# A change to a kernel

A Trainium2 kernel in raw Bass. Each change is traced through the code before it is run; then its result is given, and at the end why.

## The inputs

From the reference program:

~~~python
kernel_name = 'mk_dlrm_tower_d1_rec_r8_a6b819'
~~~

The reference program's inputs, by name, type and shape:

~~~text
dense_ctx: float32 [1024, 16]
ids: int32 [1024, 32]
tbl_0: float32 [1000, 32]
tbl_1: float32 [12500, 32]
tbl_2: float32 [1000, 32]
tbl_3: float32 [1000, 32]
tbl_4: float32 [12500, 32]
tbl_5: float32 [1000, 32]
tbl_6: float32 [12500, 32]
tbl_7: float32 [12500, 32]
tbl_8: float32 [12500, 32]
tbl_9: float32 [12500, 32]
tbl_10: float32 [1250, 32]
tbl_11: float32 [1000, 32]
tbl_12: float32 [125000, 32]
tbl_13: float32 [1250, 32]
tbl_14: float32 [125000, 32]
tbl_15: float32 [1000, 32]
tbl_16: float32 [125000, 32]
tbl_17: float32 [1250, 32]
tbl_18: float32 [1250, 32]
tbl_19: float32 [1000, 32]
tbl_20: float32 [1250, 32]
tbl_21: float32 [1250, 32]
tbl_22: float32 [1250, 32]
tbl_23: float32 [12500, 32]
tbl_24: float32 [1250, 32]
tbl_25: float32 [1250, 32]
tbl_26: float32 [125000, 32]
tbl_27: float32 [125000, 32]
tbl_28: float32 [1000, 32]
tbl_29: float32 [1000, 32]
tbl_30: float32 [1000, 32]
tbl_31: float32 [12500, 32]
W_top1: float32 [272, 512]
b_top1: float32 [512]
W_top2: float32 [512, 256]
b_top2: float32 [256]
W_top3: float32 [256, 1]
L0_rec_filter_0: float32 [1, 1024, 128]
L0_rec_filter_1: float32 [1, 4096, 128]
~~~

## The kernel

This version passes the check below. Parts that the changes do not touch are left out, as marked.

~~~python
import concourse.bass as bass
from concourse import mybir
from contextlib import ExitStack
F32 = mybir.dt.float32
F32R = mybir.dt.float32r
I32 = mybir.dt.int32
ALU = mybir.AluOpType
ACT = mybir.ActivationFunctionType
B, F, D = 1024, 32, 32
N = 128
P = 128
BT = B // P
DG = 4
TPB = D // DG
T = BT * TPB
C = DG * P
CHUNKS = 4
HG = C // N
GROUPS = F // HG
HALF = GROUPS // 2
A_BANKS, D_BANKS = 2, 3
FIRST_BANK = 2
PAIRS = DG * HALF
Z0_AT, HI0_AT, LO0_AT = 14, 0, 0
Z_AT, HI_AT, LO_AT = (1, 4, 7), (3, 6, 9), (3, 6, 9)
L1_AT = {3: (0,), 5: (1,), 8: (2,), 11: (3, 4)}
P_AT, P_LO_AT, SUM1_AT, BASE_AT, SUM2_AT = 12, 12, 13, 13, 10
FOUR = 4
SQUARES_TILE, SQUARES_AT = FOUR - 2, 15
FOLD1_AT, FOLD2_AT = (2, 5), (2, 5)
TURN_TILE, TURN_AT, TURN_OUT_AT = TPB - 3, (0, 11), (1, 12)
KEEP_AT = (2, 5, 8, 10)
GATHERED_FIRST = 46
EARLY = 22
ROLLED_BY_ACT = ((0, 0), (0, 4))
ROLLED_BY_DVE = ((0, 1), (0, 2), (0, 3), (1, 0), (1, 1), (1, 2), (1, 3), (1, 4))
POOL_OPS = 3 * DG + 2
SPLIT_HIGH_AT = {(T - 6, 14): (0,), (T - 5, 14): (1,), (T - 4, 14): (2,), (T - 3, 14): (3,), (T - 2, 14): (4, 5),
                 (T - 2, 15): (6,), (T - 1, 0): (7,), (T - 1, 2): (8,), (T - 1, 3): (9,), (T - 1, 5): (10,),
                 (T - 1, 7): (11,)}
SPLIT_LOW_AT = {(T - 6, 15): (0,), (T - 5, 15): (1,), (T - 4, 15): (2,), (T - 3, 15): (3,), (T - 1, 1): (4,),
                (T - 1, 6): (5,), (T - 1, 9): (6,)}
SPLIT_LOW_NEEDS = (1, 2, 3, 4, 7, 11, 12)
WEIGHTS_WITH = T - 5
FEATURES2_AT = 12
H1, H2, DENSE = 512, 256, 16
TOWER_STEPS = H1 // P + H2 // P + 1
HALF_B = 512
def build_cin_tower(nc, dense_t, ids, tables, w0_pairs, w0_swapped, w0_last, w1, wt1, bt1, wt2, bt2, wt3, out):
    ctx = ExitStack()
    with ctx:
        def sb(name, shape, dt=F32):
            return ctx.enter_context(nc.sbuf_tensor(name, shape, dt))
        def sem(name):
            return ctx.enter_context(nc.semaphore(name))
        x_rows = nc.dram_tensor("x_rows", (F + F // 2, T * C), F32, kind="Internal").ap()
        w1h = sb("w1h", [P, F, N], F32R)
# ... lines 58 to 67 left out
        x_four = sb("x_four", [FOUR * F, C])
        sq_hi = sb("sq_hi", [FOUR * F, C], F32R)
        sq_lo = sb("sq_lo", [FOUR * F, C], F32R)
# ... lines 71 to 80 left out
        sum1 = sb("sum1", [P, 2 * C])
        zeros = sb("zeros", [P, C])
        sum2 = sb("sum2", [P, DG * N])
        fold1 = sb("fold1", [P, C // 2])
        fold2 = sb("fold2", [P, DG * N // 2])
        feat1 = sb("feat1", [P, BT, P])
        feat2_rows = sb("feat2_rows", [P, BT, N])
# ... lines 88 to 95 left out
        flat = "p a b -> p (a b)"
# ... lines 97 to 113 left out
        d_bank = [ctx.enter_context(nc.psum_tensor(f"d_bank{i}", [P, HG, N], F32)) for i in range(D_BANKS)]
        a_bank = [ctx.enter_context(nc.psum_tensor(f"a_bank{i}", [P, HG, N], F32)) for i in range(A_BANKS)]
        l1_bank = ctx.enter_context(nc.psum_tensor("l1_bank", [P, C], F32))
        x_bank = ctx.enter_context(nc.psum_tensor("x_bank", [P, C], F32))
        z_bank = ctx.enter_context(nc.psum_tensor("z_bank", [P, C], F32))
        whole_banks = [*(bank_[:, :, :].rearrange(flat) for bank_ in (*d_bank, *a_bank)),
                       l1_bank[:, :], x_bank[:, :], z_bank[:, :]]
        first_turn = (z_bank[:, :], l1_bank[:, :])
        early = [bank_[:, :, :].rearrange(flat) for bank_ in (a_bank[0], d_bank[0], a_bank[1], d_bank[1])]
        spread_bank = (early, [x_bank[:, :], *early[1:]])
        tower_bank = (early[2], z_bank[:, :], x_bank[:, :], early[0])
        def product_place(t, k):
            if t == 0:
                return spread_bank[0][k]
            if t == 1:
                return xb[:, 1, k + 1, :]
            return x_bank[:, :] if k == CHUNKS - 1 else z_bank[:, :]
        def rolled(t, c):
            return xb[:, t, c, :] if c else rolled_base[:, t, :]
# ... lines 133 to 138 left out
        def early_fields(c):
            if c == 0:
                return (slice(0, EARLY),)
            first = CHUNKS * (c - 1) + 1
            return slice(0, EARLY - first - 3), slice(F - first, F)
        def late_fields(c):
            if c == 0:
                return slice(EARLY, F)
            first = CHUNKS * (c - 1) + 1
            return slice(EARLY - first - 3, F - first)
# ... lines 149 to 154 left out
        gathered = [sem("gathered0"), sem("gathered1")]
# ... lines 156 to 172 left out
        base_in_sbuf = sem("base_in_sbuf")
        turned = sem("turned")
        turned_out = sem("turned_out")
        e_ready = sem("e_ready")
        base_in_psum = sem("base_in_psum")
        z_ready = sem("z_ready")
        z_hi_ready = sem("z_hi_ready")
        z_lo_ready = sem("z_lo_ready")
        squared = sem("squared")
        stack_ready = sem("stack_ready")
        four_squared = sem("four_squared")
        four_split = sem("four_split")
# ... lines 185 to 187 left out
        p_lo_ready = sem("p_lo_ready")
        d_done = sem("d_done")
        a_done = sem("a_done")
        sum1_cleared = sem("sum1_cleared")
        sum1_added = sem("sum1_added")
        d_added = sem("d_added")
        a_scaled = sem("a_scaled")
        pool_summed = sem("pool_summed")
        combined = sem("combined")
        rows_folded = sem("rows_folded")
        cols_folded = sem("cols_folded")
# ... lines 199 to 205 left out
        tower_out = sem("tower_out")
        def wait(eng, semaphore, value):
            if value > 0:
                eng.wait_ge(semaphore, value)
        def group_no(t, at):
            return PAIRS * t + at
        def a_no(t, at):
            return group_no(t, at) % A_BANKS
        def d_no(t, at):
            return (group_no(t, at) + FIRST_BANK) % D_BANKS
        def pool_steps(t, k):
            return POOL_OPS * t + k
        def all_gathered(b):
            return 16 * (F * (b // 2 + 1) - (0 if b % 2 else EARLY))
        def turns_in(t):
            return t % TPB == TURN_TILE and t // TPB + 1 < BT
        def squares_in(t):
            if t == 0:
                return 0
            return (t + 2) // FOUR if t % FOUR == SQUARES_TILE and t + 2 < T else None
        def kept(t):
            return len(KEEP_AT) * t // TPB + 1
        def loads_of(t):
            return 80 * (t // 2)
        block = ctx.enter_context(nc.Block())
        @block.sync
        def _(sp):
# ... lines 233 to 241 left out
            def write_x_rows(b):
                sp.wait_ge(turned_out, 2 * b + 2)
                for q in range(4):
                    for row, fields in ((0, F), (F, F // 2)):
# ... lines 246 to 319 left out
            def add(out_, in0, in1):
                nc.gpsimd.tensor_tensor(out_, in0, in1, ALU.add).then_inc(pool_summed, 1)
            def tile(t):
                for j in range(DG):
                    ring = HALF * (j % 2)
                    at = 3 * j
                    for half in range(2):
                        pool.wait_ge(d_added, group_no(t, HALF * j + 2 * half + 2))
                        if half == 0:
                            wait(pool, pool_summed, pool_steps(t, at))
                        add(pair[:, half, :], mixed[:, ring + 2 * half, :], mixed[:, ring + 2 * half + 1, :])
                    pool.wait_ge(pool_summed, pool_steps(t, at + 2))
                    add(a_sum[:, j, :], pair[:, 0, :], pair[:, 1, :])
                    if GATHERED_FIRST + DG * t + j < BT * F:
                        gather(GATHERED_FIRST + DG * t + j)
                pool.wait_ge(pool_summed, pool_steps(t, 3 * DG))
                add(a_sum[:, :, 0:2 * N], a_sum[:, :, 0:2 * N], a_sum[:, :, 2 * N:4 * N])
                pool.wait_ge(pool_summed, pool_steps(t, 3 * DG + 1))
                wait(pool, combined, t - 1)
                add(a_part[:, t % 2, :, :], a_sum[:, :, 0:N], a_sum[:, :, N:2 * N])
# ... lines 340 to 344 left out
        def _(act):
# ... lines 346 to 355 left out
            def turn_out(b, half, turn):
                wait(act, x_rows_out, 128 * b)
                act.wait_ge(turned, 2 * b + half + 1)
                nc.scalar.activation(x_t[:, half * DG:(half + 1) * DG, :].rearrange("p g b -> p (g b)"),
                                     turn, ACT.Copy).then_inc(turned_out, 1)
            def keep_scalars(b, piece):
                act.wait_ge(gathered[b % 2], all_gathered(b))
                pieces = len(KEEP_AT)
                tiles, rows = TPB // pieces, D // pieces
                at = (b % 2) * TPB + piece * tiles
                ring = e_ring[:, at:at + tiles, :].rearrange("p g (j f) -> p (g j) f", f=F)
                nc.scalar.activation(ring, landing[b % 2][:, 0:F, piece * rows:(piece + 1) * rows].rearrange(
                    "p f d -> p d f"), ACT.Copy).then_inc(e_ready, 1)
            def layer1_out(t):
                act.wait_ge(l1_done, t + 1)
                nc.scalar.activation(p_hi[:, t % 2, :], l1_bank[:, :], ACT.Relu).then_inc(p_ready, 1)
            def base(t):
                act.wait_ge(loaded[t % 2], loads_of(t))
                act.wait_ge(z_lo_ready, CHUNKS * t)
                if turns_in(t - 2):
                    act.wait_ge(turned_out, 2 * ((t - 2) // TPB + 2))
                nc.scalar.activation(x_bank[:, :], xb[:, t % 2, 0, :], ACT.Copy).then_inc(base_in_psum, 1)
            def high_part(t, k):
                act.wait_ge(z_ready, CHUNKS * t + k + 1)
                wait(act, l1_done, t)
                nc.scalar.activation(z_hi[:, k, :], product_place(t, k), ACT.Copy).then_inc(z_hi_ready, 1)
            def square_four(n, t):
                act.wait_ge(four_in, 16 * (n + 1))
                act.wait_ge(sum1_added, t + 1 if t == 0 else t + 2)
                nc.scalar.activation(l1_bank[:, :], x_four[:, :], ACT.Square).then_inc(four_squared, 1)
                if n > 0:
                    act.wait_ge(stacked[0], 48 * (FOUR * n // 2 - 1))
                    act.wait_ge(stacked[1], 48 * (FOUR * n // 2))
                nc.scalar.activation(sq_hi[:, :], x_four[:, :], ACT.Square).then_inc(four_squared, 1)
            def square_first(step):
                if step == 0:
                    act.wait_ge(base_in_sbuf, 1)
                    nc.scalar.activation(x_bank[F:2 * F, :], xb[F:2 * F, 0, 0, :], ACT.Square).then_inc(squared, 1)
                else:
                    nc.scalar.activation(z_stack[:, 0, :], xb[0:3 * F, 0, 0, :], ACT.Square).then_inc(squared, 1)
            def relu_layer2(t):
                act.wait_ge(pool_summed, pool_steps(t, POOL_OPS))
                act.wait_ge(z_lo_ready, CHUNKS * (t + 3) - 1 if t + 2 < T else CHUNKS * T)
                nc.scalar.activation(z_bank[:, :], a_part[:, t % 2, :, :].rearrange(flat), ACT.Relu).then_inc(relued, 1)
            def tile(t):
                act.wait_ge(e_ready, kept(t))
                for at in range(PAIRS):
                    j, g, n = at // HALF, at % HALF, group_no(t, at)
                    act.wait_ge(a_done, n + 1)
                    wait(act, d_added, n + 1 - 2 * HALF)
                    for h in range(HG):
                        field = j * F + 2 * HG * g + h
                        last = nc.scalar.activation(scaled[:, at % (2 * HALF), h * N:(h + 1) * N],
                                                    a_bank[a_no(t, at)][:, h, :], ACT.Copy,
                                                    scale=e_ring[:, t % (2 * TPB), field:field + 1])
                    last.then_inc(a_scaled, 1)
                    if t == 0 and at in KEEP_AT[1:]:
                        keep_scalars(0, KEEP_AT.index(at))
                    if turns_in(t) and at == TURN_OUT_AT[0]:
                        turn_out(t // TPB + 1, 0, l1_bank[:, :])
                    if turns_in(t) and at == TURN_OUT_AT[1]:
                        turn_out(t // TPB + 1, 1, x_bank[:, :])
                    if t // TPB + 1 < BT and t % TPB == TURN_TILE + 1 and at in KEEP_AT:
                        keep_scalars(t // TPB + 1, KEEP_AT.index(at))
                    if t + 1 < T:
                        if at == HI0_AT and t > 0:
                            high_part(t + 1, 0)
                        if at in HI_AT:
                            high_part(t + 1, HI_AT.index(at) + 1)
                        if at == P_AT:
                            layer1_out(t + 1)
                    if at == SUM2_AT and t > 0:
                        relu_layer2(t - 1)
                    if t + 2 < T and at == BASE_AT:
                        base(t + 2)
                    if squares_in(t) is not None and at == (1 if t == 0 else SQUARES_AT):
                        square_four(squares_in(t), t)
                    for k in SPLIT_HIGH_AT.get((t, at), ()):
                        split_high(k)
                    if t + 1 == T and at == FEATURES2_AT - 2:
                        features2_high(0)
            def split_high(k):
# ... lines 438 to 445 left out
                if k == 11:
                    act.wait_ge(cols_folded, BT)
                dst, src = (
                    (wt1h[:, 0, :], wt1_sb[:, 0, :]),
# ... lines 450 to 461 left out
            def features2_high(half):
                act.wait_ge(rows_turned, half + 1)
                nc.scalar.activation(feat2h[:, half * HALF_B:(half + 1) * HALF_B], l1_bank[:, :],
                                     ACT.Copy).then_inc(feat_hi, 1)
            def base_out(t, from_bank):
                act.wait_ge(spread, t * (CHUNKS + 1) + 1)
                nc.scalar.activation(xb[:, t, 0, :], from_bank, ACT.Copy).then_inc(base_in_sbuf, 1)
            def roll_early(t, c):
                for fields in early_fields(c):
                    to, of = roll_part(t, c, fields)
                    nc.scalar.activation(to, of, ACT.Copy).then_inc(rolled_early, 1)
            def roll(t, c):
                to, of = roll_part(t, c, late_fields(c))
                nc.scalar.activation(to, of, ACT.Copy).then_inc(rolled_act, 1)
            act.wait_ge(gathered_early, 16 * EARLY)
            nc.scalar.activation(landing[0][:, F:F + F // 2, :], landing[0][:, 0:F // 2, :], ACT.Copy).then_inc(
                extended, 1)
            turn_out(0, 0, first_turn[0])
            act.wait_ge(extended, 1)
            for t in range(2):
                for c in range(CHUNKS + 1):
                    roll_early(t, c)
            act.wait_ge(gathered[0], all_gathered(0))
            for t, c in ROLLED_BY_ACT:
                roll(t, c)
            base_out(0, x_bank[:, :])
            turn_out(0, 1, first_turn[1])
            high_part(0, 0)
            for step in range(2):
                square_first(step)
            for k in range(1, CHUNKS):
                high_part(0, k)
            keep_scalars(0, 0)
            layer1_out(0)
            base_out(1, z_bank[:, :])
            high_part(1, 0)
            for t in range(T):
                tile(t)
# ... lines 500 to 502 left out
            for half in range(2):
                cols = slice(half * HALF_B, (half + 1) * HALF_B)
                if half == 1:
                    act.wait_ge(cols_folded, 2 * BT)
                    nc.scalar.activation(feat1h[:, cols], feat1_cols[:, cols], ACT.Copy).then_inc(feat_hi, 1)
                    features2_high(1)
                for c in range(H1 // P):
# ... lines 510 to 523 left out
                nc.scalar.activation(y_sb[:, cols], tower_bank[step % 4][0:1, :],
                                     ACT.Copy).then_inc(tower_out, 1)
        @block.vector
        def _(dve):
# ... lines 528 to 537 left out
            nc.vector.tensor_tensor(w0_stack[2 * F:3 * F, :], w0c, w0_stack[0:F, :].bitcast(F32),
                                    ALU.subtract).then_inc(w0_ready, 1)
            nc.vector.memset(zeros[:, :], 0.0)
            for half in range(2):
                nc.vector.memset(sum1[:, half * C:(half + 1) * C], 0.0).then_inc(sum1_cleared, 1)
            for k, bank_ in enumerate(whole_banks):
                fields = slice(HG * k, HG * (k + 1))
                dve.wait_ge(w1_hi_ready, k + 1)
# ... lines 546 to 549 left out
            def products(t, k):
                if t < 2:
                    dve.wait_ge(base_in_sbuf, t + 1)
                    dve.wait_ge(spread, t * (CHUNKS + 1) + k + 2)
                    one, other = spread_bank[t][k], xb[:, t, 0, :]
                else:
                    dve.wait_ge(base_in_psum, t - 1)
                    one, other = x_bank[:, :], xb[:, t % 2, k + 1, :]
                    if k == CHUNKS - 1:
                        dve.wait_ge(z_ready, CHUNKS * t + k)
                    else:
                        dve.wait_ge(z_lo_ready, CHUNKS * t + k if k else CHUNKS * (t - 1) + CHUNKS - 1)
                        if k == 0:
                            wait(dve, combined, t - 2)
                nc.vector.tensor_tensor(product_place(t, k), one, other, ALU.mult).then_inc(z_ready, 1)
            def low_product(t, k):
                dve.wait_ge(z_hi_ready, CHUNKS * t + k + 1)
                nc.vector.tensor_tensor(z_lo[:, k, :], product_place(t, k), z_hi[:, k, :].bitcast(F32),
                                        ALU.subtract).then_inc(z_lo_ready, 1)
            def stack_low_first():
                dve.wait_ge(squared, 2)
                nc.vector.tensor_tensor(z_stack[F:2 * F, 0, :], x_bank[F:2 * F, :],
                                        z_stack[F:2 * F, 0, :].bitcast(F32),
                                        ALU.subtract).then_inc(stack_ready, 1)
            def low_four(n):
                dve.wait_ge(four_squared, 2 * (n + 1))
                nc.vector.tensor_tensor(sq_lo[:, :], l1_bank[:, :], sq_hi[:, :].bitcast(F32),
                                        ALU.subtract).then_inc(four_split, 1)
            def low_part(t):
                dve.wait_ge(p_ready, t + 1)
                nc.vector.scalar_tensor_tensor(out=p_lo[:, t % 2, :], in0=l1_bank[:, :], scalar=0.0,
                                               in1=p_hi[:, t % 2, :].bitcast(F32), op0=ALU.max,
                                               op1=ALU.subtract).then_inc(p_lo_ready, 1)
            def sum_layer1(t):
                wait(dve, sum1_added, t)
                dve.wait_ge(sum1_cleared, t // TPB + 1)
                at = (t // TPB % 2) * C
                new = sum1[:, at:at + C]
                nc.vector.scalar_tensor_tensor(out=new, in0=l1_bank[:, :], scalar=0.0, in1=new,
                                               op0=ALU.max, op1=ALU.add).then_inc(sum1_added, 1)
            def fold_layer1(b, step):
                at = (b & 1) * C
                if step == 0:
                    dve.wait_ge(sum1_added, TPB * (b + 1))
                    nc.vector.tensor_tensor(fold1[:, :], sum1[:, bass.ds(at, C // 2)],
                                            sum1[:, bass.ds(at + C // 2, C // 2)], ALU.add).then_inc(cols_folded, 1)
                else:
                    dve.wait_ge(cols_folded, 2 * b + 1)
                    nc.vector.tensor_tensor(feat1[:, bass.ds(b, 1), :].rearrange(flat), fold1[:, 0:P],
                                            fold1[:, P:2 * P], ALU.add).then_inc(cols_folded, 1)
                    nc.vector.tensor_copy(sum1[:, bass.ds(at, C)], zeros[:, :]).then_inc(sum1_cleared, 1)
            def sum_layer2(t):
                if t + 1 < T:
                    dve.wait_ge(relued, t + 1)
                    new = z_bank[:, :]
                else:
                    dve.wait_ge(pool_summed, pool_steps(t, POOL_OPS))
                    new = a_part[:, t % 2, :, :].rearrange(flat)
                if t % TPB == 0:
                    nc.vector.tensor_scalar(sum2[:, :], new, 0.0, None, ALU.max).then_inc(combined, 1)
                else:
                    wait(dve, combined, t)
                    nc.vector.scalar_tensor_tensor(out=sum2[:, :], in0=new, scalar=0.0, in1=sum2[:, :],
                                                   op0=ALU.max, op1=ALU.add).then_inc(combined, 1)
            def fold_layer2(b, step):
                if step == 0:
                    dve.wait_ge(combined, TPB * (b + 1))
                    nc.vector.tensor_tensor(fold2[:, :], sum2[:, 0:2 * N], sum2[:, 2 * N:4 * N],
                                            ALU.add).then_inc(rows_folded, 1)
                else:
                    dve.wait_ge(rows_folded, 2 * b + 1)
                    nc.vector.tensor_tensor(feat2_rows[:, bass.ds(b, 1), :].rearrange(flat), fold2[:, 0:N],
                                            fold2[:, N:2 * N], ALU.add).then_inc(rows_folded, 1)
            def tile(t):
                dve.wait_ge(e_ready, kept(t))
                for at in range(PAIRS):
                    j, g, n = at // HALF, at % HALF, group_no(t, at)
                    slot = at % (2 * HALF)
                    if g == 0:
                        wait(dve, pool_summed, pool_steps(t, 3 * j - 4) if j >= 2 else
                             pool_steps(t - 1, 3 * j + 8) if t > 0 else 0)
                    dve.wait_ge(d_done, n + 1)
                    dve.wait_ge(a_scaled, n + 1)
                    for h in range(HG):
                        field = j * F + 2 * HG * g + HG + h
                        cols = slice(h * N, (h + 1) * N)
                        last = nc.vector.scalar_tensor_tensor(
                            out=mixed[:, slot, cols], in0=d_bank[d_no(t, at)][:, h, :],
                            scalar=e_ring[:, t % (2 * TPB), field:field + 1], in1=scaled[:, slot, cols],
                            op0=ALU.mult, op1=ALU.add)
                    last.then_inc(d_added, 1)
                    if t + 1 < T:
                        if at == LO0_AT:
                            low_product(t + 1, 0)
                        if at in Z_AT and t > 0:
                            products(t + 1, Z_AT.index(at) + 1)
                        if at in LO_AT:
                            low_product(t + 1, LO_AT.index(at) + 1)
                        if at == P_LO_AT:
                            low_part(t + 1)
                        if at == SUM1_AT:
                            sum_layer1(t + 1)
                    if t + 2 < T and at == Z0_AT:
                        products(t + 2, 0)
                    if squares_in(t) is not None and at == (2 if t == 0 else SQUARES_AT):
                        low_four(squares_in(t))
                    for k in SPLIT_LOW_AT.get((t, at), ()):
                        split_low(k)
                    if t + 1 == T and at == FEATURES2_AT:
                        features_low(0, 2)
                    if at == SUM2_AT and t > 0:
                        sum_layer2(t - 1)
                    if t > TPB and t % TPB == 1 and at in FOLD2_AT:
                        fold_layer2(t // TPB - 1, FOLD2_AT.index(at))
                    if t > TPB and t % TPB == 2 and at in FOLD1_AT:
                        fold_layer1(t // TPB - 1, FOLD1_AT.index(at))
            def split_low(k):
                dve.wait_ge(tower_hi, SPLIT_LOW_NEEDS[k])
                dst, full, high = (
                    (wt1l[:, 0, :], wt1_sb[:, 0, :], wt1h[:, 0, :]),
                    (wt1l[:, 1, :], wt1_sb[:, 1, :], wt1h[:, 1, :]),
                    (wt2l[:, 0:2, :], wt2_sb[:, 0:2, :], wt2h[:, 0:2, :]),
                    (wt2l[:, 2:4, :], wt2_sb[:, 2:4, :], wt2h[:, 2:4, :]),
                    (wd_stack[2 * F:2 * F + DENSE, :], wt1_dense, wd_stack[0:DENSE, :]),
                    (dense_stack[F:F + DENSE, :], dense_sb, dense_stack[0:DENSE, :]),
                    (feat1l[:, 0:HALF_B], feat1_cols[:, 0:HALF_B], feat1h[:, 0:HALF_B]))[k]
                nc.vector.tensor_tensor(dst, full, high.bitcast(F32), ALU.subtract).then_inc(tower_lo, 1)
            def features_low(half, layer):
                cols = slice(half * HALF_B, (half + 1) * HALF_B)
                dve.wait_ge(feat_hi, 1 if half == 0 else 1 + layer)
                dst, full, high = ((feat1l[:, cols], feat1_cols[:, cols], feat1h[:, cols]) if layer == 1 else
                                   (feat2l[:, cols], l1_bank[:, :], feat2h[:, cols]))
                nc.vector.tensor_tensor(dst, full, high.bitcast(F32), ALU.subtract).then_inc(feat_lo, 1)
            def tower_low(half):
                cols = slice(half * HALF_B, (half + 1) * HALF_B)
# ... lines 685 to 688 left out
            dve.wait_ge(extended, 1)
            dve.wait_ge(gathered[0], all_gathered(0))
            for t, c in ROLLED_BY_DVE:
                to, of = roll_part(t, c, late_fields(c))
                nc.vector.tensor_copy(to, of).then_inc(rolled_dve, 1)
            for k in range(CHUNKS):
                products(0, k)
            for k in range(CHUNKS):
                low_product(0, k)
            stack_low_first()
            low_part(0)
            sum_layer1(0)
            for k in range(CHUNKS):
                products(1, k)
            for t in range(T):
# ... lines 704 to 713 left out
        def _(pe):
            def transposes(b, half, turn):
                for k in range(4):
                    f = 4 * (half * 4 + k)
                    last = nc.tensor.transpose(turn[:, k * P:(k + 1) * P],
                                               landing[b % 2][:, f:f + 4, :].rearrange("p f d -> p (f d)"),
                                               ident[:, :])
                last.then_inc(turned, 1)
            def spread_fields(t, c, bank_):
                turns = rolled(t, c)
                if (t, c) in ROLLED_BY_ACT:
                    pe.wait_ge(rolled_act, ROLLED_BY_ACT.index((t, c)) + 1)
                else:
                    pe.wait_ge(rolled_dve, ROLLED_BY_DVE.index((t, c)) + 1)
                for j in range(DG):
                    last = nc.tensor.transpose(bank_[:, j * P:(j + 1) * P], turns[:, j * P:(j + 1) * P], ident[:, :])
                last.then_inc(spread, 1)
            def layer1(t, k):
                if k == 0:
                    wait(pe, sum1_added, t)
                    if t == 0:
                        pe.wait_ge(turned_out, 2)
                    elif turns_in(t - 1):
                        pe.wait_ge(turned_out, 2 * ((t - 1) // TPB + 1) + 1)
                    if t > 0:
                        pe.wait_ge(four_split, t // FOUR + 1)
                if k < CHUNKS:
                    pe.wait_ge(z_lo_ready, CHUNKS * t + k + 1)
                    nc.tensor.matmul(l1_bank[:, :], w0h[:, k, :], z_hi[:, k, :], start=k == 0, stop=False)
                    nc.tensor.matmul(l1_bank[:, :], w0l[:, k, :], z_hi[:, k, :], start=False, stop=False)
                    nc.tensor.matmul(l1_bank[:, :], w0h[:, k, :], z_lo[:, k, :], start=False, stop=False)
                else:
                    if t == 0:
                        pe.wait_ge(stack_ready, 1)
                    else:
                        pe.wait_ge(stacked[t % 2], 48 * ((t + 1) // 2))
                    nc.tensor.matmul(l1_bank[:, :], w0_stack[:, :], z_stack[:, t % 2, :], start=False,
                                     stop=True).then_inc(l1_done, 1)
            def group(bank_, j, h, par):
                cols = slice(j * P, (j + 1) * P)
                o = bank_[:, :, :].rearrange(flat)
                hi = w1h[:, h:h + HG, :].rearrange("p a b -> p (a b)")
                lo = w1l[:, h:h + HG, :].rearrange("p a b -> p (a b)")
                nc.tensor.matmul(o, p_hi[:, par, cols], hi, start=True, stop=False)
                nc.tensor.matmul(o, p_hi[:, par, cols], lo, start=False, stop=False)
                return nc.tensor.matmul(o, p_lo[:, par, cols], hi, start=False, stop=True)
            def turn_features(half):
                pe.wait_ge(rows_folded, (half + 1) * BT)
                wait(pe, feat_lo, half)
                for k in range(DG):
                    last = nc.tensor.transpose(l1_bank[:, k * P:(k + 1) * P], feat2_rows[:, half * DG + k, :],
                                               ident[:, :])
                last.then_inc(rows_turned, 1)
            def tile(t):
                pe.wait_ge(p_ready, t + 1)
                pe.wait_ge(p_lo_ready, t + 1)
                for at in range(PAIRS):
                    j, g, n = at // HALF, at % HALF, group_no(t, at)
                    wait(pe, a_scaled, n + 1 - A_BANKS)
                    if n == 1:
                        pe.wait_ge(z_ready, CHUNKS + 3)
                    group(a_bank[a_no(t, at)], j, 2 * HG * g, t % 2).then_inc(a_done, 1)
                    wait(pe, d_added, n + 1 - D_BANKS)
                    if n in (1, 2):
                        pe.wait_ge(z_ready, CHUNKS + 2 * n)
                    group(d_bank[d_no(t, at)], j, 2 * HG * g + HG, t % 2).then_inc(d_done, 1)
                    if t + 1 == T and at == 1:
                        pe.wait_ge(sum1_added, T)
                        turn_features(0)
                    if turns_in(t):
                        b = t // TPB + 1
                        if at == TURN_AT[0]:
                            pe.wait_ge(gathered[b % 2], all_gathered(b))
                            pe.wait_ge(sum1_added, t + 1)
                            transposes(b, 0, l1_bank[:, :])
                    if t + 1 < T:
                        for k in L1_AT.get(at, ()):
                            layer1(t + 1, k)
                    if turns_in(t) and at == TURN_AT[1]:
                        pe.wait_ge(z_lo_ready, CHUNKS * (t + 2))
                        transposes(t // TPB + 1, 1, x_bank[:, :])
            pe.wait_ge(ident_made, 2)
            pe.wait_ge(w1_ready, len(whole_banks))
            pe.wait_ge(gathered_early, 16 * EARLY)
            transposes(0, 0, first_turn[0])
            pe.wait_ge(rolled_early, 2 * sum(len(early_fields(c)) for c in range(CHUNKS + 1)))
            spread_fields(0, 0, x_bank[:, :])
            for k in range(CHUNKS):
                spread_fields(0, k + 1, spread_bank[0][k])
            pe.wait_ge(gathered[0], all_gathered(0))
            transposes(0, 1, first_turn[1])
            pe.wait_ge(w0_ready, 1)
            for k in range(CHUNKS + 1):
                layer1(0, k)
            spread_fields(1, 0, z_bank[:, :])
            for k in range(CHUNKS):
                spread_fields(1, k + 1, spread_bank[1][k])
            for t in range(T):
                tile(t)
            pe.wait_ge(combined, T - 1)
            step = 0
            def bank_of(step, rows):
                wait(pe, tower_out, step - 4)
                if step == 3:
                    pe.wait_ge(a_scaled, PAIRS * T)
                return tower_bank[step % 4][0:rows, :]
            for half in range(2):
# ... lines 821 to 825 left out
                for c in range(H1 // P):
                    step += 1
                    o, n = bank_of(step, P), slice(c * P, (c + 1) * P)
                    nc.tensor.matmul(o, wd_stack[:, n], dense_stack[:, cols], start=True, stop=False)
                    wait(pe, feat_lo, 2 * half)
                    for w, feat in ((wt1h, feat1h), (wt1l, feat1h), (wt1h, feat1l)):
                        nc.tensor.matmul(o, w[:, 0, n], feat[:, cols], start=False, stop=False)
# ... lines 833 to 852 left out
def kernel(**inputs):
# ... lines 854 to 860 left out
    def chunked(rows):
        return np.ascontiguousarray(w0[rows.ravel()].reshape(CHUNKS, P, N).transpose(1, 0, 2))
# ... lines 863 to 875 left out
    def declare(name, a):
        return nc.dram_tensor(f"in_{name}", a.shape, mybir.dt.from_np(a.dtype), kind="ExternalInput").ap()
    args = {name: declare(name, a) for name, a in arrays.items()}
    args["tables"] = [declare(name, a) for name, a in tables.items()]
    args["out"] = nc.dram_tensor("out_y", (B, 1), F32, kind="ExternalOutput").ap()
# ... lines 881 to 885 left out
~~~

## The check

Each version is built for the chip and then run in the instruction-level simulator with its race detector on. The run must end, and the outputs must be finite and agree with the reference within bounds. A version can fail by a data race, a semaphore race, a deadlock, NaN or inf, wrong values, a read of memory that it has not written, or a refusal by the build. The simulator fills memory that was never written with NaN and refuses most reads of bytes that still belong to an earlier tile. The race detector takes semaphore waits and drains, with what follows from them, as order. Queue order serves between TensorE's matmuls and transposes, except in the row-tile case below; on another engine it does not order a compute instruction's write after an earlier compute instruction's read, whatever the distance. It also counts as data races, when nothing orders them, two engines on one PSUM bank and 32-partition quadrant, reads included; two matmuls from different row tiles of one tiling mode into one bank and quadrant; and two Pool instructions in which different Q7 cores both read or both write the same 16 partitions, the cores being counted from each operand's start partition. A wait on an engine's compute instruction covers its earlier compute instructions. Most reads of SBUF or PSUM bytes last written under another tensor's name are refused, padding included.

## Change 1, to the kernel above

~~~diff
--- before.py
+++ after.py
@@ -21,28 +21,29 @@
 A_BANKS, D_BANKS = 2, 3
 FIRST_BANK = 2
 PAIRS = DG * HALF
-Z0_AT, HI0_AT, LO0_AT = 14, 0, 0
-Z_AT, HI_AT, LO_AT = (1, 4, 7), (3, 6, 9), (3, 6, 9)
-L1_AT = {3: (0,), 5: (1,), 8: (2,), 11: (3, 4)}
-P_AT, P_LO_AT, SUM1_AT, BASE_AT, SUM2_AT = 12, 12, 13, 13, 10
+Z0_AT, HI0_AT, LO0_AT = 13, 15, 15
+Z_AT, HI_AT, LO_AT = (0, 3, 6), (2, 5, 8), (2, 5, 8)
+L1_AT = {4: (0,), 6: (1,), 9: (2,), 11: (3, 4)}
+P_AT, P_LO_AT, SUM1_AT, BASE_AT, SUM2_AT = 12, 12, 1, 13, 11
 FOUR = 4
-SQUARES_TILE, SQUARES_AT = FOUR - 2, 15
-FOLD1_AT, FOLD2_AT = (2, 5), (2, 5)
-TURN_TILE, TURN_AT, TURN_OUT_AT = TPB - 3, (0, 11), (1, 12)
-KEEP_AT = (2, 5, 8, 10)
+SQUARES_TILE, SQUARES_AT, FIRST_SQUARES_AT = FOUR - 2, 7, 3
+FOLD_AT, FOLD2_TILE, FOLD1_TILE = (7, 9), 1, 3
+TURN_TILE, TURN_AT, TURN_OUT_AT = TPB - 3, (8, 11), (10, 12)
+KEEP_AT = (1, 4, 9, 10)
 GATHERED_FIRST = 46
 EARLY = 22
+WARM_BEFORE, WARM_MATMULS = 3, 10
 ROLLED_BY_ACT = ((0, 0), (0, 4))
 ROLLED_BY_DVE = ((0, 1), (0, 2), (0, 3), (1, 0), (1, 1), (1, 2), (1, 3), (1, 4))
 POOL_OPS = 3 * DG + 2
 SPLIT_HIGH_AT = {(T - 6, 14): (0,), (T - 5, 14): (1,), (T - 4, 14): (2,), (T - 3, 14): (3,), (T - 2, 14): (4, 5),
                  (T - 2, 15): (6,), (T - 1, 0): (7,), (T - 1, 2): (8,), (T - 1, 3): (9,), (T - 1, 5): (10,),
                  (T - 1, 7): (11,)}
-SPLIT_LOW_AT = {(T - 6, 15): (0,), (T - 5, 15): (1,), (T - 4, 15): (2,), (T - 3, 15): (3,), (T - 1, 1): (4,),
+SPLIT_LOW_AT = {(T - 5, 4): (0,), (T - 4, 4): (1,), (T - 3, 4): (2,), (T - 2, 4): (3,), (T - 1, 1): (4,),
                 (T - 1, 6): (5,), (T - 1, 9): (6,)}
 SPLIT_LOW_NEEDS = (1, 2, 3, 4, 7, 11, 12)
 WEIGHTS_WITH = T - 5
-FEATURES2_AT = 12
+FEATURES2_AT, TURN_FEATURES_AT = 12, 4
 H1, H2, DENSE = 512, 256, 16
 TOWER_STEPS = H1 // P + H2 // P + 1
 HALF_B = 512
@@ -118,9 +119,9 @@
         z_bank = ctx.enter_context(nc.psum_tensor("z_bank", [P, C], F32))
         whole_banks = [*(bank_[:, :, :].rearrange(flat) for bank_ in (*d_bank, *a_bank)),
                        l1_bank[:, :], x_bank[:, :], z_bank[:, :]]
-        first_turn = (z_bank[:, :], l1_bank[:, :])
+        first_turn = (z_bank[:, :], d_bank[FIRST_BANK][:, :, :].rearrange(flat))
         early = [bank_[:, :, :].rearrange(flat) for bank_ in (a_bank[0], d_bank[0], a_bank[1], d_bank[1])]
-        spread_bank = (early, [x_bank[:, :], *early[1:]])
+        spread_bank = (early, [*early[1:], x_bank[:, :]])
         tower_bank = (early[2], z_bank[:, :], x_bank[:, :], early[0])
         def product_place(t, k):
             if t == 0:
@@ -188,7 +189,7 @@
         p_lo_ready = sem("p_lo_ready")
         d_done = sem("d_done")
         a_done = sem("a_done")
-        sum1_cleared = sem("sum1_cleared")
+        fold_staged = sem("fold_staged")
         sum1_added = sem("sum1_added")
         d_added = sem("d_added")
         a_scaled = sem("a_scaled")
@@ -217,6 +218,14 @@
             return POOL_OPS * t + k
         def all_gathered(b):
             return 16 * (F * (b // 2 + 1) - (0 if b % 2 else EARLY))
+        def folds_in(t):
+            if t > TPB and t % TPB == FOLD2_TILE:
+                return t // TPB - 1, 2
+            if t > TPB and t % TPB == FOLD1_TILE:
+                return t // TPB - 1, 1
+            return None
+        def fold_no(b, layer, step):
+            return 4 * b + (0 if layer == 2 else 2) + step + 1
         def turns_in(t):
             return t % TPB == TURN_TILE and t // TPB + 1 < BT
         def squares_in(t):
@@ -381,12 +390,29 @@
                 nc.scalar.activation(z_hi[:, k, :], product_place(t, k), ACT.Copy).then_inc(z_hi_ready, 1)
             def square_four(n, t):
                 act.wait_ge(four_in, 16 * (n + 1))
-                act.wait_ge(sum1_added, t + 1 if t == 0 else t + 2)
-                nc.scalar.activation(l1_bank[:, :], x_four[:, :], ACT.Square).then_inc(four_squared, 1)
+                if t == 0:
+                    act.wait_ge(base_in_sbuf, 2)
+                else:
+                    act.wait_ge(z_lo_ready, CHUNKS * (t + 2) - 1)
+                nc.scalar.activation(z_bank[:, :], x_four[:, :], ACT.Square).then_inc(four_squared, 1)
                 if n > 0:
                     act.wait_ge(stacked[0], 48 * (FOUR * n // 2 - 1))
                     act.wait_ge(stacked[1], 48 * (FOUR * n // 2))
                 nc.scalar.activation(sq_hi[:, :], x_four[:, :], ACT.Square).then_inc(four_squared, 1)
+            def stage_fold(t, step):
+                b, layer = folds_in(t)
+                if step == 0:
+                    act.wait_ge(z_lo_ready, CHUNKS * (t + 2) - 1)
+                if layer == 2:
+                    act.wait_ge(combined, TPB * (b + 1))
+                    wait(act, rows_folded, 2 * b + step)
+                    src = (sum2[:, 0:2 * N], fold2[:, 0:N])[step]
+                else:
+                    act.wait_ge(sum1_added, TPB * (b + 1))
+                    wait(act, cols_folded, 2 * b + step)
+                    at = (b % 2) * C
+                    src = (sum1[:, at:at + C // 2], fold1[:, 0:P])[step]
+                nc.scalar.activation(z_bank[:, 0:(2 * N, N)[step]], src, ACT.Copy).then_inc(fold_staged, 1)
             def square_first(step):
                 if step == 0:
                     act.wait_ge(base_in_sbuf, 1)
@@ -396,6 +422,13 @@
             def relu_layer2(t):
                 act.wait_ge(pool_summed, pool_steps(t, POOL_OPS))
                 act.wait_ge(z_lo_ready, CHUNKS * (t + 3) - 1 if t + 2 < T else CHUNKS * T)
+                if squares_in(t + 1) is not None:
+                    act.wait_ge(four_split, squares_in(t + 1) + 1)
+                if folds_in(t + 1) is not None:
+                    b, layer = folds_in(t + 1)
+                    act.wait_ge(rows_folded if layer == 2 else cols_folded, 2 * b + 2)
+                if turns_in(t + 1):
+                    act.wait_ge(turned_out, 2 * ((t + 1) // TPB + 1) + 1)
                 nc.scalar.activation(z_bank[:, :], a_part[:, t % 2, :, :].rearrange(flat), ACT.Relu).then_inc(relued, 1)
             def tile(t):
                 act.wait_ge(e_ready, kept(t))
@@ -412,23 +445,26 @@
                     if t == 0 and at in KEEP_AT[1:]:
                         keep_scalars(0, KEEP_AT.index(at))
                     if turns_in(t) and at == TURN_OUT_AT[0]:
-                        turn_out(t // TPB + 1, 0, l1_bank[:, :])
-                    if turns_in(t) and at == TURN_OUT_AT[1]:
-                        turn_out(t // TPB + 1, 1, x_bank[:, :])
+                        turn_out(t // TPB + 1, 0, z_bank[:, :])
+                    if folds_in(t) is not None and at in FOLD_AT:
+                        stage_fold(t, FOLD_AT.index(at))
                     if t // TPB + 1 < BT and t % TPB == TURN_TILE + 1 and at in KEEP_AT:
                         keep_scalars(t // TPB + 1, KEEP_AT.index(at))
                     if t + 1 < T:
-                        if at == HI0_AT and t > 0:
-                            high_part(t + 1, 0)
                         if at in HI_AT:
                             high_part(t + 1, HI_AT.index(at) + 1)
                         if at == P_AT:
                             layer1_out(t + 1)
                     if at == SUM2_AT and t > 0:
                         relu_layer2(t - 1)
-                    if t + 2 < T and at == BASE_AT:
-                        base(t + 2)
-                    if squares_in(t) is not None and at == (1 if t == 0 else SQUARES_AT):
+                    if turns_in(t) and at == TURN_OUT_AT[1]:
+                        turn_out(t // TPB + 1, 1, x_bank[:, :])
+                    if t + 2 < T:
+                        if at == BASE_AT:
+                            base(t + 2)
+                        if at == HI0_AT:
+                            high_part(t + 2, 0)
+                    if squares_in(t) is not None and at == (FIRST_SQUARES_AT if t == 0 else SQUARES_AT):
                         square_four(squares_in(t), t)
                     for k in SPLIT_HIGH_AT.get((t, at), ()):
                         split_high(k)
@@ -485,15 +521,16 @@
             for t, c in ROLLED_BY_ACT:
                 roll(t, c)
             base_out(0, x_bank[:, :])
+            high_part(0, 0)
+            high_part(0, 1)
+            square_first(0)
+            high_part(0, 2)
+            high_part(0, 3)
+            square_first(1)
+            base_out(1, z_bank[:, :])
             turn_out(0, 1, first_turn[1])
-            high_part(0, 0)
-            for step in range(2):
-                square_first(step)
-            for k in range(1, CHUNKS):
-                high_part(0, k)
             keep_scalars(0, 0)
             layer1_out(0)
-            base_out(1, z_bank[:, :])
             high_part(1, 0)
             for t in range(T):
                 tile(t)
@@ -538,8 +575,6 @@
             nc.vector.tensor_tensor(w0_stack[2 * F:3 * F, :], w0c, w0_stack[0:F, :].bitcast(F32),
                                     ALU.subtract).then_inc(w0_ready, 1)
             nc.vector.memset(zeros[:, :], 0.0)
-            for half in range(2):
-                nc.vector.memset(sum1[:, half * C:(half + 1) * C], 0.0).then_inc(sum1_cleared, 1)
             for k, bank_ in enumerate(whole_banks):
                 fields = slice(HG * k, HG * (k + 1))
                 dve.wait_ge(w1_hi_ready, k + 1)
@@ -561,6 +596,8 @@
                         dve.wait_ge(z_lo_ready, CHUNKS * t + k if k else CHUNKS * (t - 1) + CHUNKS - 1)
                         if k == 0:
                             wait(dve, combined, t - 2)
+                            if t == 2:
+                                dve.wait_ge(four_split, 1)
                 nc.vector.tensor_tensor(product_place(t, k), one, other, ALU.mult).then_inc(z_ready, 1)
             def low_product(t, k):
                 dve.wait_ge(z_hi_ready, CHUNKS * t + k + 1)
@@ -582,22 +619,29 @@
                                                op1=ALU.subtract).then_inc(p_lo_ready, 1)
             def sum_layer1(t):
                 wait(dve, sum1_added, t)
-                dve.wait_ge(sum1_cleared, t // TPB + 1)
                 at = (t // TPB % 2) * C
                 new = sum1[:, at:at + C]
-                nc.vector.scalar_tensor_tensor(out=new, in0=l1_bank[:, :], scalar=0.0, in1=new,
-                                               op0=ALU.max, op1=ALU.add).then_inc(sum1_added, 1)
+                if t % TPB == 0:
+                    wait(dve, cols_folded, 2 * (t // TPB - 1) if t >= 2 * TPB else 0)
+                    nc.vector.tensor_scalar(new, l1_bank[:, :], 0.0, None, ALU.max).then_inc(sum1_added, 1)
+                else:
+                    nc.vector.scalar_tensor_tensor(out=new, in0=l1_bank[:, :], scalar=0.0, in1=new,
+                                                   op0=ALU.max, op1=ALU.add).then_inc(sum1_added, 1)
+            def lower(b, layer, step, rest):
+                if b + 1 == BT:
+                    return rest
+                dve.wait_ge(fold_staged, fold_no(b, layer, step))
+                return z_bank[:, 0:(2 * N, N)[step]]
             def fold_layer1(b, step):
-                at = (b & 1) * C
+                at = (b % 2) * C
                 if step == 0:
                     dve.wait_ge(sum1_added, TPB * (b + 1))
-                    nc.vector.tensor_tensor(fold1[:, :], sum1[:, bass.ds(at, C // 2)],
-                                            sum1[:, bass.ds(at + C // 2, C // 2)], ALU.add).then_inc(cols_folded, 1)
+                    nc.vector.tensor_tensor(fold1[:, :], lower(b, 1, 0, sum1[:, at:at + C // 2]),
+                                            sum1[:, at + C // 2:at + C], ALU.add).then_inc(cols_folded, 1)
                 else:
                     dve.wait_ge(cols_folded, 2 * b + 1)
-                    nc.vector.tensor_tensor(feat1[:, bass.ds(b, 1), :].rearrange(flat), fold1[:, 0:P],
+                    nc.vector.tensor_tensor(feat1[:, b, :], lower(b, 1, 1, fold1[:, 0:P]),
                                             fold1[:, P:2 * P], ALU.add).then_inc(cols_folded, 1)
-                    nc.vector.tensor_copy(sum1[:, bass.ds(at, C)], zeros[:, :]).then_inc(sum1_cleared, 1)
             def sum_layer2(t):
                 if t + 1 < T:
                     dve.wait_ge(relued, t + 1)
@@ -614,11 +658,11 @@
             def fold_layer2(b, step):
                 if step == 0:
                     dve.wait_ge(combined, TPB * (b + 1))
-                    nc.vector.tensor_tensor(fold2[:, :], sum2[:, 0:2 * N], sum2[:, 2 * N:4 * N],
+                    nc.vector.tensor_tensor(fold2[:, :], lower(b, 2, 0, sum2[:, 0:2 * N]), sum2[:, 2 * N:4 * N],
                                             ALU.add).then_inc(rows_folded, 1)
                 else:
                     dve.wait_ge(rows_folded, 2 * b + 1)
-                    nc.vector.tensor_tensor(feat2_rows[:, bass.ds(b, 1), :].rearrange(flat), fold2[:, 0:N],
+                    nc.vector.tensor_tensor(feat2_rows[:, b, :], lower(b, 2, 1, fold2[:, 0:N]),
                                             fold2[:, N:2 * N], ALU.add).then_inc(rows_folded, 1)
             def tile(t):
                 dve.wait_ge(e_ready, kept(t))
@@ -638,20 +682,23 @@
                             scalar=e_ring[:, t % (2 * TPB), field:field + 1], in1=scaled[:, slot, cols],
                             op0=ALU.mult, op1=ALU.add)
                     last.then_inc(d_added, 1)
+                    if t == 0 and at == 0:
+                        low_product(1, 0)
+                    if at == SUM1_AT:
+                        sum_layer1(t)
                     if t + 1 < T:
-                        if at == LO0_AT:
-                            low_product(t + 1, 0)
                         if at in Z_AT and t > 0:
                             products(t + 1, Z_AT.index(at) + 1)
                         if at in LO_AT:
                             low_product(t + 1, LO_AT.index(at) + 1)
                         if at == P_LO_AT:
                             low_part(t + 1)
-                        if at == SUM1_AT:
-                            sum_layer1(t + 1)
-                    if t + 2 < T and at == Z0_AT:
-                        products(t + 2, 0)
-                    if squares_in(t) is not None and at == (2 if t == 0 else SQUARES_AT):
+                    if t + 2 < T:
+                        if at == Z0_AT:
+                            products(t + 2, 0)
+                        if at == LO0_AT:
+                            low_product(t + 2, 0)
+                    if squares_in(t) is not None and at == (FIRST_SQUARES_AT if t == 0 else SQUARES_AT):
                         low_four(squares_in(t))
                     for k in SPLIT_LOW_AT.get((t, at), ()):
                         split_low(k)
@@ -659,10 +706,9 @@
                         features_low(0, 2)
                     if at == SUM2_AT and t > 0:
                         sum_layer2(t - 1)
-                    if t > TPB and t % TPB == 1 and at in FOLD2_AT:
-                        fold_layer2(t // TPB - 1, FOLD2_AT.index(at))
-                    if t > TPB and t % TPB == 2 and at in FOLD1_AT:
-                        fold_layer1(t // TPB - 1, FOLD1_AT.index(at))
+                    if folds_in(t) is not None and at in FOLD_AT:
+                        b, layer = folds_in(t)
+                        (fold_layer2 if layer == 2 else fold_layer1)(b, FOLD_AT.index(at))
             def split_low(k):
                 dve.wait_ge(tower_hi, SPLIT_LOW_NEEDS[k])
                 dst, full, high = (
@@ -697,7 +743,6 @@
                 low_product(0, k)
             stack_low_first()
             low_part(0)
-            sum_layer1(0)
             for k in range(CHUNKS):
                 products(1, k)
             for t in range(T):
@@ -728,15 +773,12 @@
                 for j in range(DG):
                     last = nc.tensor.transpose(bank_[:, j * P:(j + 1) * P], turns[:, j * P:(j + 1) * P], ident[:, :])
                 last.then_inc(spread, 1)
+            def warm(matmuls):
+                for _ in range(matmuls):
+                    nc.tensor.matmul(l1_bank[:, :], w1h[:, 0, :], w1h[:, 0:HG, :].rearrange(flat), start=True, stop=True)
             def layer1(t, k):
                 if k == 0:
                     wait(pe, sum1_added, t)
-                    if t == 0:
-                        pe.wait_ge(turned_out, 2)
-                    elif turns_in(t - 1):
-                        pe.wait_ge(turned_out, 2 * ((t - 1) // TPB + 1) + 1)
-                    if t > 0:
-                        pe.wait_ge(four_split, t // FOUR + 1)
                 if k < CHUNKS:
                     pe.wait_ge(z_lo_ready, CHUNKS * t + k + 1)
                     nc.tensor.matmul(l1_bank[:, :], w0h[:, k, :], z_hi[:, k, :], start=k == 0, stop=False)
@@ -770,22 +812,24 @@
                 for at in range(PAIRS):
                     j, g, n = at // HALF, at % HALF, group_no(t, at)
                     wait(pe, a_scaled, n + 1 - A_BANKS)
+                    if n == 0:
+                        pe.wait_ge(turned_out, 2)
                     if n == 1:
-                        pe.wait_ge(z_ready, CHUNKS + 3)
+                        pe.wait_ge(z_ready, CHUNKS + 2)
                     group(a_bank[a_no(t, at)], j, 2 * HG * g, t % 2).then_inc(a_done, 1)
                     wait(pe, d_added, n + 1 - D_BANKS)
-                    if n in (1, 2):
-                        pe.wait_ge(z_ready, CHUNKS + 2 * n)
+                    if n == 2:
+                        pe.wait_ge(z_ready, CHUNKS + 3)
                     group(d_bank[d_no(t, at)], j, 2 * HG * g + HG, t % 2).then_inc(d_done, 1)
-                    if t + 1 == T and at == 1:
+                    if t + 1 == T and at == TURN_FEATURES_AT:
                         pe.wait_ge(sum1_added, T)
                         turn_features(0)
                     if turns_in(t):
                         b = t // TPB + 1
                         if at == TURN_AT[0]:
                             pe.wait_ge(gathered[b % 2], all_gathered(b))
-                            pe.wait_ge(sum1_added, t + 1)
-                            transposes(b, 0, l1_bank[:, :])
+                            pe.wait_ge(z_lo_ready, CHUNKS * (t + 2) - 1)
+                            transposes(b, 0, z_bank[:, :])
                     if t + 1 < T:
                         for k in L1_AT.get(at, ()):
                             layer1(t + 1, k)
@@ -797,16 +841,20 @@
             pe.wait_ge(gathered_early, 16 * EARLY)
             transposes(0, 0, first_turn[0])
             pe.wait_ge(rolled_early, 2 * sum(len(early_fields(c)) for c in range(CHUNKS + 1)))
+            pe.wait_ge(gathered[0], all_gathered(0) - 16 * WARM_BEFORE)
+            warm(WARM_MATMULS)
             spread_fields(0, 0, x_bank[:, :])
             for k in range(CHUNKS):
                 spread_fields(0, k + 1, spread_bank[0][k])
             pe.wait_ge(gathered[0], all_gathered(0))
             transposes(0, 1, first_turn[1])
+            pe.wait_ge(turned_out, 1)
+            spread_fields(1, 0, z_bank[:, :])
+            warm(WARM_MATMULS // 2)
             pe.wait_ge(w0_ready, 1)
-            for k in range(CHUNKS + 1):
-                layer1(0, k)
-            spread_fields(1, 0, z_bank[:, :])
+            layer1(0, 0)
             for k in range(CHUNKS):
+                layer1(0, k + 1)
                 spread_fields(1, k + 1, spread_bank[1][k])
             for t in range(T):
                 tile(t)
~~~

### Trace

1. The hunks in order:
   - Constants: DVE/ACT/PE work moves within a tile. SUM1_AT=1, SQUARES_AT=7, FIRST_SQUARES_AT=3, FOLD_AT=(7,9), TURN_AT=(8,11), L1_AT starts at 4, and WARM_* is added.
   - `first_turn[1]` becomes d_bank[2]; `spread_bank[1]` becomes d0, a1, d1, x_bank.
   - `sum1_cleared` is replaced by `fold_staged`; helpers `folds_in` and `fold_no` are added.
   - ACT: `square_four` writes z_bank, `stage_fold` is new, `relu_layer2` has more waits, and the tile and prologue orders change.
   - DVE: sum1 memsets are removed; `products` gains a four_split wait at t==2; `sum_layer1` initialises with tensor_scalar; folds read z_bank through `lower`; the tile order changes.
   - PE: `warm` writes l1_bank; `layer1` loses its turned_out and four_split waits; `tile` and the prologue are rearranged.

2. Sizes: TPB=8, T=64, BT=8, PAIRS=16, HG=4. `warm` streams w1h[:, 0:4, :], 512 columns into one fp32 bank, both operands F32R and already written (`pe.wait_ge(w1_ready, len(whole_banks))`). Its result is overwritten by `start=k == 0` of layer1(0,0) on the same PE queue. It is legal.

3. PE prologue. Could a spread of t=1 overwrite a bank still read for t=0? layer1(0,1) waits z_lo_ready 2, so low_product(0,1) has left d0 before spread(1,1) writes d0. The pairs z_lo_ready 3 with a1, and 4 with d1, follow the same way. layer1(0,4) waits stack_ready, after the last x_bank read, before spread(1,4) writes x_bank. z_bank is guarded by `pe.wait_ge(turned_out, 1)`. In tile 0, d_bank[2] (n=0) is guarded by `turned_out, 2`; a1 (n=1) by z_ready 6, which is products(1,1); d0 (n=1) by the same; d1 (n=2) by z_ready 7.

4. Does the ACT prologue deadlock? base_out(1) needs spread 6, which needs turned_out 1, from ACT's first turn. layer1_out(0) needs l1_done 1, which needs the four high parts and both squares, all issued earlier. DVE's low_part(0) needs p_ready 1, and ACT reaches that without products(1,*). No cycle appears.

5. z_bank in middle tile t. DVE writes products(t+1,1) at 0 and products(t+1,2) at 3; low_product(t+1,2) at 5 gives z_lo_ready 4(t+1)+3 = CHUNKS*(t+2)-1. Squares, folds and turns wait for exactly that. Tiles mod 8 are 2 and 6 for squares, 1 and 3 for folds, 5 for turns, so they do not overlap. relu_layer2(t-1) at 11 waits four_split, rows/cols_folded 2b+2 or turned_out 2b+1. products(t+2,0) at 13 waits combined t, given by sum_layer2(t-1) at 11. The bank's schedule itself closes.

6. Folds. At t=9: b=0, layer 2, fold_no 1 and 2; at t=11: layer 1, 3 and 4; at t=17: 5 and 6. stage_fold step 1 waits rows_folded 2b+1, so fold2 is written and the step-0 z_bank read is finished. sum2 is rewritten by sum_layer2(8), behind relued 9, behind both ACT stages. sum1's first half is rewritten at t=16 behind `cols_folded` 2; at t=56 the wait is 12, fold b=5 of tile 51. b=7 takes `return rest`. Each DVE add has only one PSUM input. The removed memsets are covered by tensor_scalar at t%8==0.

7. x_bank: base(t+2) at 13 waits z_lo_ready 4(t+2) and turned_out 2(t//8+2); the turn at 12 comes earlier on ACT. high_part(t+2,0) at 15 waits l1_done t+2, given by layer1(t+1,4) at 11. Both close.

8. `pe.wait_ge(gathered[0], all_gathered(0) - 16 * WARM_BEFORE)` waits 160-48=112, an intermediate count of ten gathers. Could different increments meet it? The body of `gather` is left out, so whether anything orders these DMAs cannot be read. The Trainium skill's DMA page says that an intermediate value of a shared semaphore does not tell which bytes have landed. Here no data hangs on it: the roll and transposes wait for 160. A semaphore-race report is possible but not shown by printed lines.

9. Squares, traced through the consumer. `square_four` now runs `nc.scalar.activation(z_bank[:, :], x_four[:, :], ACT.Square)`. Does `low_four` follow it? The DVE hunks cover `products` at lines 561 to 566 and resume at 582 inside `low_part`; `low_four` lies between and is unchanged: `nc.vector.tensor_tensor(sq_lo[:, :], l1_bank[:, :], sq_hi[:, :].bitcast(F32), ALU.subtract)`. It still reads l1_bank. The exact squares in z_bank have no reader before later overwrites.

10. First trip, tile 0. DVE at 3 waits four_squared 2 and reads l1_bank, which holds layer1(0), or layer1(1) if PE has moved on. PE at 4 issues layer1(1,0) into l1_bank. Its waits up to there:
   - `wait(pe, sum1_added, t)` with t=1: met by DVE at 1, before low_four.
   - z_lo_ready 5: low_product(1,0), DVE at 0.
   - a_scaled n+1-2 = 3: ACT at 2, before square_four on ACT at 3.
   - d_added n+1-3 = 2: DVE at 1.
   - p_ready 1, p_lo_ready 1, turned_out 2, z_ready 7: products(1,2) is in the prologue.

   The old `pe.wait_ge(four_split, t // FOUR + 1)` was removed. None of these orders low_four's read before layer1(1,0)'s write, and nothing orders it after layer1(1). This is a DVE read and a PE write of the same PSUM bank and quadrants with no order.

11. Middle trip, tile 2. low_four(1) at 7 reads l1_bank; layer1(3,0) at 4 and layer1(3,1) at 6 write it, and layer1(3,2) at 9 follows. low_four at 7 has waited d_done n+1 for at 7, after those two earlier matmul sets on PE. layer1(3,2) waits z_lo_ready 15, from DVE at 5, and by at 9 d_added only through at 6. The read at 7 is unordered with it, so the race recurs. The Trainium skill's PSUM page says that the chip does not arbitrate such a collision but raises an error, reads by VectorE beside TensorE writes included.

12. Values. sq_lo = layer-1 sums minus rounded squares, not the small remainder, and it reaches z_stack through the stack DMAs (left out). Wrong values would therefore follow as well, but they are seen only at the final comparison.

13. Ranking. The l1_bank race in tile 0 exists on every schedule because the ordering edge is absent. Wrong values come behind it. The intermediate gathered wait comes earlier in time but is only possible. The forecast is a data race between `low_four` and `layer1(1, 0)` on l1_bank.

Verdict before the run: it fails with a data race (chance of passing: 3 in 100).

### Result

The version failed with a semaphore race.

~~~text
SemaphoreRace: PE (I-20238) waits for semaphore $106 gathered0 >= 112, which can be met by Pool (I-1016) (incremented it to 16), Pool (I-1019) (incremented it to 32), Pool (I-1022) (incremented it to 48), Pool (I-1025) (incremented it to 64), Pool (I-1028) (incremented it to 80), Pool (I-1031) (incremented it to 96), Pool (I-1034) (incremented it to 112) and also by Pool (I-1025) (incremented it to 64), Pool (I-1028) (incremented it to 80), Pool (I-1031) (incremented it to 96), Pool (I-1034) (incremented it to 112), Pool (I-1037) (incremented it to 128), Pool (I-1040) (incremented it to 144), Pool (I-1043) (incremented it to 160): on hardware the wait may pass after either.
~~~

## Why change 1 failed

Another version passed the same check. Against the failing version:

~~~diff
--- before.py
+++ after.py
@@ -32,7 +32,7 @@
 KEEP_AT = (1, 4, 9, 10)
 GATHERED_FIRST = 46
 EARLY = 22
-WARM_BEFORE, WARM_MATMULS = 3, 10
+WARM_MATMULS = 10
 ROLLED_BY_ACT = ((0, 0), (0, 4))
 ROLLED_BY_DVE = ((0, 1), (0, 2), (0, 3), (1, 0), (1, 1), (1, 2), (1, 3), (1, 4))
 POOL_OPS = 3 * DG + 2
@@ -610,7 +610,7 @@
                                         ALU.subtract).then_inc(stack_ready, 1)
             def low_four(n):
                 dve.wait_ge(four_squared, 2 * (n + 1))
-                nc.vector.tensor_tensor(sq_lo[:, :], l1_bank[:, :], sq_hi[:, :].bitcast(F32),
+                nc.vector.tensor_tensor(sq_lo[:, :], z_bank[:, :], sq_hi[:, :].bitcast(F32),
                                         ALU.subtract).then_inc(four_split, 1)
             def low_part(t):
                 dve.wait_ge(p_ready, t + 1)
@@ -841,7 +841,6 @@
             pe.wait_ge(gathered_early, 16 * EARLY)
             transposes(0, 0, first_turn[0])
             pe.wait_ge(rolled_early, 2 * sum(len(early_fields(c)) for c in range(CHUNKS + 1)))
-            pe.wait_ge(gathered[0], all_gathered(0) - 16 * WARM_BEFORE)
             warm(WARM_MATMULS)
             spread_fields(0, 0, x_bank[:, :])
             for k in range(CHUNKS):
~~~

`pe.wait_ge(gathered[0], all_gathered(0) - 16 * WARM_BEFORE)` waits for a part of one semaphore's count. `all_gathered(0)` is 16 * (32 - 22) = 160, ten gathers at 16 each; minus 48 it is 112, seven of the ten. The message lists the gathers from I-1016 to I-1034, which reach 112, and a different seven, from I-1025 to I-1043, which reach 160: nothing fixes which seven finish first. The deciding rule is the checker's, given in the message: a wait must not be satisfiable by different increments, where one that it did not count is ordered neither after the wait nor after those that it counted. The Trainium skill's DMA page agrees that DMAs finish independently and that a partial count does not tell which bytes have landed.

The repair deletes the wait and the `WARM_BEFORE` constant. That cures it, because the wait only set the time at which `warm` starts. `warm` reads `w1h`, covered by `pe.wait_ge(w1_ready, len(whole_banks))`, and writes `l1_bank`, which `layer1(0, 0)` restarts with `start=k == 0`. The late rolls and `transposes(0, 1, ...)` still wait for all 160. On a chip an early pass would only move the warm-up, so only the checker objects to this wait (not run on a chip).

The trace in hindsight. Step 8 found the right wait and rightly computed 112, an intermediate count of the ten gathers (seven of the ten). It then left the race as "possible but not shown by printed lines", and step 13 ranked it behind the bank race although it noted that the wait comes earlier. It treated harmless data as a reason to discount the report, whereas the check fails on ambiguous increments whatever is read. The printed code pointed the other way: `all_gathered` asks for the full count everywhere else, and only the new line subtracts from it. That `gather` is left out does not weaken the DMA page's rule.

The second fault, in steps 9 to 11, holds on the code: `low_four` still read `l1_bank` while `layer1` could write it. No run of the failing version showed it. The passing version does not have it, since it reads `z_bank`. The old kernel was protected by `pe.wait_ge(four_split, t // FOUR + 1)`, which the change removed.

To carry over. When a change adds a wait for less than the full count of a semaphore that several DMAs increment, ask whether a different subset of them can reach that value; if so, expect a semaphore race from this checker even where no data depends on the wait.
